# A change to a kernel

A Trainium2 kernel in Tile. Each change is traced through the code before it is run; then its result is given, and at the end why.

## The reference

~~~python
import numpy as np
import jax
import jax.numpy as jnp
def _softmax(x, axis=-1):
    return jax.nn.softmax(x, axis=axis)
def _gelu(x):
    return jax.nn.gelu(x, approximate=True)
def _silu(x):
    return jax.nn.silu(x)
def _sigmoid(x):
    return jax.nn.sigmoid(x)
def _layernorm(x, axis=-1, eps=1e-05):
    m = jnp.mean(x, axis=axis, keepdims=True)
    v = jnp.var(x, axis=axis, keepdims=True)
    return (x - m) / jnp.sqrt(v + eps)
def _scatter_add(tgt, idx, src, axis=0):
    return tgt.at[idx].add(src)
def _segment_sum(src, seg, n):
    return jax.ops.segment_sum(src, seg, n)
kernel_name = 'mk_prb_d1_jaxref_r4_309c20'
def setup_inputs(seed: int=0):
    np.random.seed(seed)
    _w = jnp.asarray
    def _L0_attn_setup():
        import jax, jax.numpy as jnp
        import numpy as np
        B, T, C = (8, 256, 512)
        def wkv(time_decay, time_first, k, v):
            w = -jnp.exp(time_decay)
            u = time_first
            b, t, c = k.shape
            k_t = jnp.transpose(k, (1, 0, 2))
            v_t = jnp.transpose(v, (1, 0, 2))
            def step(carry, kv):
                p, q, o = carry
                kt, vt = kv
                no = jnp.maximum(o, u + kt)
                A = jnp.exp(o - no)
                Bc = jnp.exp(u + kt - no)
                y = (A * p + Bc * vt) / (A * q + Bc)
                no2 = jnp.maximum(w + o, kt)
                A2 = jnp.exp(w + o - no2)
                B2 = jnp.exp(kt - no2)
                return ((A2 * p + B2 * vt, A2 * q + B2, no2), y)
            init = (jnp.zeros((b, c), k.dtype), jnp.zeros((b, c), k.dtype), jnp.full((b, c), -1e+38, k.dtype))
            _, y = jax.lax.scan(step, init, (k_t, v_t))
            return jnp.transpose(y, (1, 0, 2))
        key = jax.random.key(seed)
        k1, k2, k3, k4, k5 = jax.random.split(key, 5)
        x = jax.random.normal(k1, (B, T, C), dtype=jnp.float32)
        W_rvk = jax.random.normal(k2, (3 * C, C), dtype=jnp.float32) / np.sqrt(C).astype(np.float32)
        W_out = jax.random.normal(k3, (C, C), dtype=jnp.float32) / np.sqrt(C).astype(np.float32)
        time_decay = jax.random.normal(k4, (C,), dtype=jnp.float32) * 0.1
        time_first = jax.random.normal(k5, (C,), dtype=jnp.float32) * 0.1
        return {'x': x, 'W_rvk': W_rvk, 'W_out': W_out, 'time_decay': time_decay, 'time_first': time_first}
    _L0_attn_in = _L0_attn_setup()
    def _L0_ffn_setup():
        import jax, jax.numpy as jnp
        import numpy as np
        B, S, H = (2, 512, 512)
        INTER = 256
        N_ROUTED = 8
        ZERO = 4
        TOTAL = N_ROUTED + ZERO
        TOP_K = 2
        SCALE = 1.5
        key = jax.random.key(seed)
        k0, k1, k2, k3, k4, k5 = jax.random.split(key, 6)
        w = 0.02
        return {'hidden_states': jax.random.normal(k0, (B, S, H), jnp.float32), 'classifier_w': jax.random.normal(k1, (TOTAL, H), jnp.float32) * w, 'e_score_correction_bias': jax.random.normal(k2, (TOTAL,), jnp.float32) * w, 'gate_w': jax.random.normal(k3, (N_ROUTED, INTER, H), jnp.float32) * w, 'up_w': jax.random.normal(k4, (N_ROUTED, INTER, H), jnp.float32) * w, 'down_w': jax.random.normal(k5, (N_ROUTED, H, INTER), jnp.float32) * w}
    _L0_ffn_in = _L0_ffn_setup()
    _d = {'L0_attn_x': _L0_attn_in['x'], 'L0_attn_W_rvk': _L0_attn_in['W_rvk'], 'L0_attn_W_out': _L0_attn_in['W_out'], 'L0_attn_time_decay': _L0_attn_in['time_decay'], 'L0_attn_time_first': _L0_attn_in['time_first'], 'L0_ffn_classifier_w': _L0_ffn_in['classifier_w'], 'L0_ffn_e_score_correction_bias': _L0_ffn_in['e_score_correction_bias'], 'L0_ffn_gate_w': _L0_ffn_in['gate_w'], 'L0_ffn_up_w': _L0_ffn_in['up_w'], 'L0_ffn_down_w': _L0_ffn_in['down_w']}
    _x0 = _d['L0_attn_x']
    _d['L0_attn_x'] = jax.random.normal(jax.random.fold_in(jax.random.key(seed), 1), (1, 2048, 512), dtype=_x0.dtype)
    del _x0
    return _d
def reference(L0_attn_x, L0_attn_W_rvk, L0_attn_W_out, L0_attn_time_decay, L0_attn_time_first, L0_ffn_classifier_w, L0_ffn_e_score_correction_bias, L0_ffn_gate_w, L0_ffn_up_w, L0_ffn_down_w):
    def _L0_attn_ref(x, W_rvk, W_out, time_decay, time_first):
        import jax, jax.numpy as jnp
        import numpy as np
        B, T, C = (8, 256, 512)
        def wkv(time_decay, time_first, k, v):
            w = -jnp.exp(time_decay)
            u = time_first
            b, t, c = k.shape
            k_t = jnp.transpose(k, (1, 0, 2))
            v_t = jnp.transpose(v, (1, 0, 2))
            def step(carry, kv):
                p, q, o = carry
                kt, vt = kv
                no = jnp.maximum(o, u + kt)
                A = jnp.exp(o - no)
                Bc = jnp.exp(u + kt - no)
                y = (A * p + Bc * vt) / (A * q + Bc)
                no2 = jnp.maximum(w + o, kt)
                A2 = jnp.exp(w + o - no2)
                B2 = jnp.exp(kt - no2)
                return ((A2 * p + B2 * vt, A2 * q + B2, no2), y)
            init = (jnp.zeros((b, c), k.dtype), jnp.zeros((b, c), k.dtype), jnp.full((b, c), -1e+38, k.dtype))
            _, y = jax.lax.scan(step, init, (k_t, v_t))
            return jnp.transpose(y, (1, 0, 2))
        rvk = jnp.einsum('btc,dc->btd', x, W_rvk)
        r, v, k = jnp.split(rvk, 3, axis=-1)
        y = jax.nn.sigmoid(r) * wkv(time_decay, time_first, k, v)
        return jnp.einsum('btc,dc->btd', y, W_out)
    def _L0_ffn_ref(hidden_states, classifier_w, e_score_correction_bias, gate_w, up_w, down_w):
        import jax, jax.numpy as jnp
        import numpy as np
        B, S, H = (2, 512, 512)
        INTER = 256
        N_ROUTED = 8
        ZERO = 4
        TOTAL = N_ROUTED + ZERO
        TOP_K = 2
        SCALE = 1.5
        x = hidden_states
        total = classifier_w.shape[0]
        n_routed = gate_w.shape[0]
        logits = jnp.einsum('bsh,eh->bse', x, classifier_w)
        probs = jax.nn.softmax(logits, axis=-1)
        biased = probs + e_score_correction_bias
        _, idx = jax.lax.top_k(biased, TOP_K)
        rw = jnp.take_along_axis(probs, idx, axis=-1) * SCALE
        w_full = jnp.sum(jax.nn.one_hot(idx, total, dtype=x.dtype) * rw[..., None], axis=-2)
        g = jnp.einsum('bsh,eih->bsei', x, gate_w)
        u = jnp.einsum('bsh,eih->bsei', x, up_w)
        act = jax.nn.silu(g) * u
        expert_out = jnp.einsum('bsei,ehi->bseh', act, down_w)
        out = jnp.einsum('bse,bseh->bsh', w_full[..., :n_routed], expert_out)
        out = out + x * jnp.sum(w_full[..., n_routed:], axis=-1, keepdims=True)
        return out
    x = L0_attn_x
    xn = _layernorm(x, axis=-1)
    x = x + _L0_attn_ref(xn, L0_attn_W_rvk, L0_attn_W_out, L0_attn_time_decay, L0_attn_time_first) + _L0_ffn_ref(xn, L0_ffn_classifier_w, L0_ffn_e_score_correction_bias, L0_ffn_gate_w, L0_ffn_up_w, L0_ffn_down_w)
    return x
~~~

## The kernel

This version passes the check below. Parts that the changes do not touch are left out, as marked.

~~~python
from contextlib import ExitStack
import numpy as np
import concourse.bass as bass
import concourse.tile as tile
from concourse import mybir
from concourse._compat import with_exitstack
from concourse.masks import make_identity, make_upper_triangular
F32 = mybir.dt.float32
BF16 = mybir.dt.bfloat16
I32 = mybir.dt.int32
U16 = mybir.dt.uint16
AF = mybir.ActivationFunctionType
ALU = mybir.AluOpType
AX = mybir.AxisListType
SP = mybir.EngineType.SP
P = 128
T = 2048
C = 512
CC = C // P
TB = 512
NTB = T // TB
NJ = TB // P
NT = T // P
E = 8
ET = 12
INTER = 256
IC = INTER // P
# ... lines 28 to 31 left out
MIXED = 2
GROUP = 32
TILES = 23
MIXED_AT = (3, 7)
MAX_TILES = 40
FAR = 8192.0
NV = 5
HALF = TB // 2
QW = 32
@with_exitstack
def layer(ctx: ExitStack, tc: tile.TileContext, x, w_rvk, w_out, decay, first, cls, ebias, gu, down, out):
    nc = tc.nc
    def pool(name, bufs, **kw):
        return ctx.enter_context(tc.tile_pool(name=name, bufs=bufs, **kw))
    const = pool("const", 1)
    keep = pool("keep", 1)
    xyp = pool("xy", 5)
# ... lines 49 to 52 left out
    small = pool("small", 2)
    kvp = pool("kv", 5)
# ... lines 55 to 61 left out
    ps_mm, ps_gu, ps_tr = (
        early.enter_context(tc.tile_pool(name=name, bufs=2, **psum)) for name in ("ps_mm", "ps_gu", "ps_tr")
    )
    banks = {}
    def change_banks():
        early.close()
        for name, n in (("gu", 1), ("p2", 1), ("p1", 2), ("p3", 1), ("pr", 1)):
            banks[name] = pool(f"ps_{name}", n, **psum)
    def bank(name, label, shape=(TB,)):
        return banks[name].tile([P, *shape], F32, tag=name, name=label)
    routing = ExitStack()
    rp = routing.enter_context(tc.tile_pool(name="route", bufs=1))
    xs = dram.tile([T, C], F32, tag="xs", name="xs")
    xt = {}
    def load_x(b):
        if b < 3:
            t = ewp.tile([P, NJ, C], F32, tag="gw", name=f"x{b}")
        else:
            t = xyp.tile([P, NJ, C], F32, tag="xy", name=f"x{b}")
        for j in range(NJ):
            i = b * NJ + j
            nc.sync.dma_start(t[:, j, :], x[i * P : (i + 1) * P, :])
            xt[i] = t[:, j, :]
    wrvk_sb = {}
    def load_w(n):
        wrvk_sb[n] = keep.tile([P, CC, C], F32, tag=f"wrvk{n}", name=f"wrvk{n}")
        nc.sync.dma_start(wrvk_sb[n], w_rvk[n])
    load_x(0)
    load_w(2)
    cls_sb = const.tile([P, CC, QW], F32, tag="cls", name="cls_sb")
# ... lines 92 to 97 left out
    bias_sb = const.tile([P, ET], F32, tag="bias", name="bias_sb")
    nc.sync.dma_start(bias_sb, ebias.partition_broadcast(P))
    wdec = const.tile([P, CC], F32, tag="wdec", name="wdec")
    nc.sync.dma_start(wdec, decay)
    first_sb = const.tile([P, CC], F32, tag="first", name="first_sb")
# ... lines 103 to 105 left out
    def store_xn(b):
        for j in range(NJ):
            i = b * NJ + j
            nc.sync.dma_start(xs[i * P : (i + 1) * P, :], xt[i])
    ones = const.tile([P, P], BF16, tag="ones", name="ones")
# ... lines 111 to 113 left out
    def begin_output():
        nc.gpsimd.tensor_copy(spare[:, 1:2], mx[:, 0:1])
        for b in range(NTB):
            bs = slice(b * TB, (b + 1) * TB)
            nc.gpsimd.dma_start(out[bs, :], x[bs, :])
        nc.gpsimd.dma_start(out[T:, :], blank)
    ident = const.tile([P, P], F32, tag="ident", name="ident")
    make_identity(nc, ident)
    eps_sb = const.tile([P, 2], F32, tag="eps", name="eps_sb")
    nc.gpsimd.memset(eps_sb[:, 0:1], EPS)
    halves = const.tile([P, 2, ET], F32, tag="halves", name="halves")
    by_half = ident.rearrange("p (t c e) -> p t c e", t=2, c=2)
    nc.gpsimd.tensor_add(halves, by_half[:, :, 0, :ET], by_half[:, :, 1, :ET])
    before = const.tile([P, P], BF16, tag="before", name="before")
    make_upper_triangular(nc, before, 1.0, diag=False)
    rank = const.tile([P, ET], F32, tag="rank", name="rank")
    for n in range(ET):
        nc.gpsimd.memset(rank[:, n : n + 1], float(ET - n))
    def iota(shape, pattern, cm, tag, dt, base=0):
        i32 = rp.tile([P, *shape], I32, tag=f"{tag}_i", name=f"{tag}_i")
        nc.gpsimd.iota(i32, pattern=pattern, base=base, channel_multiplier=cm)
        t = const.tile([P, *shape], dt, tag=tag, name=tag)
# ... lines 136 to 138 left out
    tiles128 = iota([MAX_TILES, 2], [[P, MAX_TILES], [0, 2]], 0, "tiles128", BF16)
    tiles_f = iota([MAX_TILES], [[P, MAX_TILES]], 0, "tiles_f", F32)
    number = iota([MIXED], [[1, MIXED]], 0, "number", F32, 1)
    expert = iota([E], [[1, E]], 0, "expert", F32)
    tok_j = iota([2, NT // 2, 2], [[0, 2], [2, NT // 2], [1, 2]], 0, "tok_j", BF16, 1)
    tok_p = iota([1], [[0, 1]], 1, "tok_p", F32)
    spare = iota([2], [[0, 2]], 1, "spare", F32, T + P)
    vals = rp.tile([P, 2, NT // 2, NV, 2], BF16, tag="vals", name="vals")
    nc.gpsimd.tensor_copy(vals[:, :, :, 0, :], tok_j)
    nc.gpsimd.tensor_copy(
        vals[:, :, :, 1, :], tok_p.unsqueeze(1).unsqueeze(2).to_broadcast([P, 2, NT // 2, 2])
    )
    one8 = rp.tile([P, E], F32, tag="one8", name="one8")
    nc.gpsimd.memset(one8, 1.0)
    hotb = rp.tile([P, NT + 1, E], BF16, tag="hotb", name="hotb")
    nc.gpsimd.memset(hotb[:, NT, :], 0.0)
    state = []
    for c in range(CC):
        s = const.tile([P, 5], F32, tag=f"state{c}", name=f"state{c}")
        nc.gpsimd.memset(s, 0.0)
        nc.gpsimd.memset(s[:, 0:1], O_INIT)
        state.append(s)
    nc.scalar.activation(eps_sb[:, 1:2], eps_sb[:, 0:1], AF.Sqrt)
    mv = const.tile([P, NT, 2], F32, tag="mv", name="mv")
    rstd = const.tile([P, NT], F32, tag="rstd", name="rstd")
# ... lines 164 to 207 stand in the diff
        for k in range(2):
            for q in range(4):
                t, h = q // 2, q % 2
                nc.tensor.matmul(
                    lg[q * QW : (q + 1) * QW, :],
                    cls_sb[:, 2 * h + k, :],
                    xnT[b][:, 2 * h + k, t * HALF : (t + 1) * HALF],
                    start=(k == 0),
                    stop=(k == 1),
                    tile_position=(0, q * QW),
                )
        lgs[b] = rows.tile([P, HALF], F32, tag="rb", name=f"lgs{b}")
        nc.scalar.copy(lgs[b], lg)
    def add_halves(b):
        block = pl[:, b * NJ : (b + 1) * NJ, :].rearrange("p (t j) e -> p t j e", t=2)
# ... lines 223 to 226 left out
    yT, kvr = {}, {}
    def project(b, c, parts=(("k", 2), ("v", 1), ("r", 0))):
        n = f"{b}_{c}"
        for name, m in parts:
            ps = ps_mm.tile([P, TB], F32, tag="mm", name=f"p{name}{n}")
            for k in range(CC):
                nc.tensor.matmul(
                    ps,
                    wrvk_sb[m][:, k, c * P : (c + 1) * P],
                    xnT[b][:, k, :],
# ... lines 237 to 241 left out
            t = (erp if name == "r" else kvp).tile([P, TB], F32, tag=name, name=f"{name}{n}")
            if name == "r":
                nc.scalar.activation(t, ps, AF.Exp, scale=-1.0)
            else:
                nc.scalar.copy(t, ps)
            kvr[b, c, name] = t
            yield
    def scan(b, c):
        n = f"{b}_{c}"
        s = state[c]
        w, cf = wdec[:, c : c + 1], cfac[:, c : c + 1]
        k = kvr[b, c, "k"]
        if c == 0:
            yT[b] = xyp.tile([P, CC, TB], F32, tag="xy", name=f"yT{b}")
        obv = wk1.tile([P, 3, TB + 1], F32, tag="obv", name=f"obv{n}")
        nc.vector.tensor_copy(obv[:, :, 0:1], s[:, 0:3].unsqueeze(2))
        o, bs, bvs = (obv[:, m, 0:TB] for m in range(3))
        o2, b2, bv = (obv[:, m, 1 : TB + 1] for m in range(3))
        nc.vector.tensor_tensor_scan(o2, w.to_broadcast([P, TB]), k, s[:, 0:1], ALU.add, ALU.max)
        a2 = wk1.tile([P, TB], F32, tag="a2", name=f"a2{n}")
        nc.vector.scalar_tensor_tensor(a2, o, w, o2, ALU.add, ALU.subtract)
        nc.vector.tensor_sub(b2, k, o2)
        yield
        nc.scalar.activation(a2, a2, AF.Exp)
        nc.scalar.activation(b2, b2, AF.Exp)
        yield
        v = kvr[b, c, "v"]
        sums = wk1.tile([P, 2, TB], F32, tag="sums", name=f"sums{n}")
        sq, sp = sums[:, 0, :], sums[:, 1, :]
        nc.vector.tensor_tensor_scan(sq, bs, a2, s[:, 3:4], ALU.add, ALU.mult)
        nc.vector.tensor_mul(bv, b2, v)
        nc.vector.tensor_tensor_scan(sp, bvs, a2, s[:, 4:5], ALU.add, ALU.mult)
        er = kvr[b, c, "r"]
        if b > 0:
            nc.scalar.activation(er, er, AF.Exp, scale=-1.0)
        den, num = sq, a2
        if b + 1 < NTB:
            nc.vector.tensor_copy(s[:, 0:3].unsqueeze(2), obv[:, :, TB : TB + 1])
            nc.vector.tensor_copy(s[:, 3:5].unsqueeze(2), sums[:, :, TB - 1 : TB])
        nc.vector.scalar_tensor_tensor(den, b2, cf, sq, ALU.mult, ALU.add)
        nc.vector.scalar_tensor_tensor(den, er, 1.0, den, ALU.add, ALU.mult)
        nc.vector.scalar_tensor_tensor(num, bv, cf, sp, ALU.mult, ALU.add)
        yield
        for hs in (slice(0, HALF), slice(HALF, TB)):
            nc.vector.reciprocal(den[:, hs], den[:, hs])
            if hs.start == 0:
                yield
        nc.vector.tensor_mul(yT[b][:, c, :], num, den)
        yield
    wsum = {}
    left, owed = {}, []
    def weights(m, k):
        return wrvk_sb[m][:, 2 * k : 2 * k + 2, :]
# ... lines 295 to 304 left out
    def r_weights(k, n):
        both = wrvk_sb[0][:, 2 * k : 2 * k + 2, :].rearrange("p k (q w n) -> p k q w n", q=2, w=2)
        return both[:, :, :, 1 - n, :]
    def sum_r_weights(first):
        if first:
            for n in (2, 3, 4):
                rsum[n] = sump.tile([P, 2, 2, P], F32, tag=f"R{n}", name=f"R{n}")
            rsum[1] = r_weights(0, 1)
            nc.vector.tensor_sub(rsum[3], r_weights(1, 1), r_weights(0, 1))
            nc.vector.tensor_sub(rsum[1], r_weights(0, 1), r_weights(0, 0))
        else:
            nc.vector.tensor_add(rsum[2], rsum[3], r_weights(0, 0))
            nc.vector.tensor_sub(rsum[4], r_weights(1, 0), rsum[2])
# ... lines 318 to 354 left out
    def seven(b, c):
# ... lines 356 to 359 left out
        def place(pool_, name):
            kvr[b, c, name] = pool_.tile([P, TB], F32, tag=name, name=f"{name}{n}")
            return kvr[b, c, name]
        def multiply(ps, m, begin, end):
            a, w = factors(b, m)
            for k in range(2):
                nc.tensor.matmul(
# ... lines 367 to 371 left out
                    skip_group_check=True,
                )
        def add(dst, src):
# ... lines 375 to 420 left out
        nc.scalar.copy(k[:, HALF:], p1[:, :HALF])
        yield
        multiply(p3, 3, False, True)
        nc.scalar.copy(more[:, :HALF], p3[:, :HALF])
        owe(lambda: add(v, more))
        next_sums((4,))
        yield
    def sevens(b, c, with_r):
        n = f"{b}_{c}"
        t, ps = {}, {}
        def place(pool_, name, c_, role):
            t[role] = kvr[b, c_, name] = pool_.tile([P, TB], F32, tag=name, name=f"{name}{b}_{c_}")
            return t[role]
        def at(m):
            which = {2: "p2", 3: "p3", 5: "p3"}.get(m, "p1")
            if with_r and which != "p2":
# ... lines 437 to 440 left out
                return ps["pr"][:, h * HALF : (h + 1) * HALF]
            if m in (1, 2, 5):
                ps[which] = bank(which, f"{which}{'r' if with_r else ''}_{n}")
            return ps[which][:, :HALF]
        def multiply(m):
            dst = at(m)
# ... lines 447 to 453 left out
            for k in range(2):
                nc.tensor.matmul(
# ... lines 456 to 460 left out
                    skip_group_check=True,
# ... lines 462 to 467 left out
        pool_, k_at, v_at = (erp, ("r", c + 1), ("r", c)) if with_r else (kvp, ("k", c), ("v", c))
        def m1():
            src = multiply(1)
            nc.scalar.copy(place(pool_, *k_at, "k")[:, :HALF], src)
        def m6():
            src = multiply(6)
            nc.scalar.copy(place(pool_, *v_at, "v")[:, :HALF], src)
        def m5():
            src = multiply(5)
            t["more"] = five.tile([P, TB], F32, tag="more", name=f"more{'r' if with_r else ''}{n}")
            nc.scalar.copy(t["more"][:, HALF:], src)
        def m2():
            src = multiply(2)
            owe(lambda: nc.vector.tensor_add(t["k"][:, :HALF], t["k"][:, :HALF], src))
        def m7():
            src = multiply(7)
            nc.scalar.copy(t["v"][:, HALF:], src)
        def m4():
            src = multiply(4)
            nc.scalar.copy(t["k"][:, HALF:], src)
        def m3():
            src = multiply(3)
            nc.scalar.copy(t["more"][:, :HALF], src)
            owe(lambda: nc.vector.tensor_add(t["v"], t["v"], t["more"]))
        return {1: m1, 2: m2, 3: m3, 4: m4, 5: m5, 6: m6, 7: m7}, next_sums
    def pair(b, c):
        A, _ = sevens(b, c, False)
        B, next_sums = sevens(b, c + 1, False)
        R, _ = sevens(b, c, True)
        order = "A1 A5 R1 A6 A2 R5 A7 A3 R6 A4 B1 R2 B5 B6 R7 B3 B7 R3 B2 B4 R4".split()
        done = set()
        for name in order:
            while owed and owed[0][0] <= clock[0]:
                owed.pop(0)[1]()
            {"A": A, "B": B, "R": R}[name[0]][int(name[1])]()
            done.add(name)
# ... lines 504 to 508 left out
    clock = [0]
    def owe(work):
        owed.append((clock[0] + 2, work))
    def emit_owed(force=False):
        while owed and (force or not head):
            owed.pop(0)[1]()
    head = True
    units = [(b, c) for b in range(NTB) for c in range(CC)]
    LEAD = 2
    def whole(gen):
# ... lines 519 to 525 stand in the diff
            yield from seven(*units[u])
        change_banks()
        for b in range(1, NTB):
            for c in range(0, CC, 2):
                yield from pair(b, c)
        emit_owed()
    products = all_products()
# ... lines 533 to 541 stand in the diff
    for _ in range(26):
# ... lines 543 to 550 stand in the diff
        else:
# ... lines 552 to 560 stand in the diff
    def wide(tag, n=1):
        shape = [P, NT, ET] if n == 1 else [P, n, NT, ET]
        return rp.tile(shape, F32, tag=tag, name=tag)
    def narrow(tag):
        return rp.tile([P, NT], F32, tag=tag, name=tag)
    def per_expert(a):
        return a.unsqueeze(2).to_broadcast([P, NT, ET])
    def per_tile(a, n=ET):
        return a.unsqueeze(1).to_broadcast([P, NT, n])
    mx = narrow("mx")
    nc.vector.tensor_reduce(mx, pl, AX.X, ALU.max)
    probs = wide("probs")
    nc.vector.tensor_tensor(probs, pl, per_expert(mx), ALU.subtract)
# ... lines 574 to 577 left out
    nc.vector.tensor_reduce(sm, probs, AX.X, ALU.add)
    nc.vector.reciprocal(sm, sm)
    nc.vector.tensor_tensor(probs, probs, per_expert(sm), ALU.mult)
    biased = wide("biased")
    nc.vector.tensor_tensor(biased, probs, per_tile(bias_sb), ALU.add)
    hot = wide("hot", 2)
    def best(n):
        top = narrow("top")
        nc.vector.tensor_reduce(top, biased, AX.X, ALU.max)
        h = hot[:, n]
        nc.vector.tensor_tensor(h, biased, per_expert(top), ALU.is_equal)
        nc.vector.tensor_tensor(h, h, per_tile(rank), ALU.mult)
        at = narrow("at")
        nc.vector.tensor_reduce(at, h, AX.X, ALU.max)
        nc.vector.tensor_tensor(h, h, per_expert(at), ALU.is_equal)
    best(0)
    nc.vector.scalar_tensor_tensor(biased, hot[:, 0], LOW, biased, ALU.mult, ALU.add)
    best(1)
    nc.vector.tensor_add(hotb[:, :NT, :], hot[:, 0, :, :E], hot[:, 1, :, :E])
    fill(9)
    pc = ps_o.tile([P, NT + 1, E], F32, tag="o", name="pc")
    nc.tensor.matmul(
        pc, ones, hotb[:, NT, :].unsqueeze(1).to_broadcast([P, NT + 1, E]), start=True, stop=False
    )
    for j in range(NT):
        nc.tensor.matmul(
            pc[:, j + 1 :, :],
            ones,
            hotb[:, j, :].unsqueeze(1).to_broadcast([P, NT - j, E]),
# ... lines 607 to 609 left out
    nc.tensor.matmul(pc, before, hotb, start=False, stop=True)
    hot8 = rp.tile([P, 2, NT, E], F32, tag="hot8", name="hot8")
    nc.vector.tensor_copy(hot8, hot[:, :, :, :E])
    real = rp.tile([P, 2, NT], F32, tag="real", name="real")
    nc.vector.tensor_reduce(real, hot8, AX.X, ALU.add)
    far = rp.tile([P, 2, NT], F32, tag="far", name="far")
    nc.vector.tensor_scalar(far, real, -FAR, FAR, ALU.mult, ALU.add)
    nc.vector.tensor_tensor(hot, hot, probs.unsqueeze(1).to_broadcast([P, 2, NT, ET]), ALU.mult)
    wts = rp.tile([P, 2, NT], F32, tag="wts", name="wts")
    nc.vector.tensor_reduce(wts, hot[:, :, :, :E], AX.X, ALU.add)
# ... lines 620 to 625 left out
    def narrow8(tag, dt=F32):
        return rp.tile([P, E], dt, tag=tag, name=tag)
    sum_first_weights()
    up_i = narrow8("up_i", I32)
    nc.vector.tensor_scalar(up_i, pc[:, NT, :], GROUP - 1.0, 0.0, ALU.add, ALU.max)
    split_i = const.tile([P, 2, E], I32, tag="split_i", name="split_i")
    nc.vector.tensor_single_scalar(split_i[:, 0, :], up_i, 2 * T - P, ALU.bitwise_and)
    nc.vector.tensor_single_scalar(split_i[:, 1, :], up_i, P - GROUP, ALU.bitwise_and)
    split = rp.tile([P, 2, E], F32, tag="split", name="split")
    nc.vector.tensor_copy(split, split_i)
# ... lines 636 to 643 stand in the diff
    nc.vector.scalar_tensor_tensor(cand, rest_places, 0.0, taken[:, 1, :], ALU.is_gt, ALU.subtract)
    nc.vector.tensor_tensor_scan(turns[:, 0, :], one8, cand, 0.0, ALU.mult, ALU.add)
    nc.vector.scalar_tensor_tensor(taken[:, 0, :], turns[:, 0, :], float(MIXED), cand, ALU.is_le, ALU.mult)
    need = narrow8("need")
    nc.vector.tensor_sub(need, cand, taken[:, 0, :])
    nc.vector.scalar_tensor_tensor(need, need, float(P), whole_places, ALU.mult, ALU.add)
    ends = narrow8("ends")
    nc.vector.tensor_tensor_scan(ends, one8, need, float(MIXED * P), ALU.mult, ALU.add)
    base = narrow8("base")
    nc.vector.tensor_sub(base, ends, need)
    pos = rp.tile([P, NT, E], F32, tag="pos", name="pos")
    nc.vector.tensor_tensor(pos, pc[:, :NT, :], per_tile(base, E), ALU.add)
    there = rp.tile([P, 2, E], F32, tag="there", name="there")
    nc.vector.scalar_tensor_tensor(there[:, 0, :], turns[:, 0, :], -1.0, taken[:, 0, :], ALU.add, ALU.mult)
    nc.vector.scalar_tensor_tensor(
        there[:, 1, :], turns[:, 1, :], -GROUP / P, taken[:, 1, :], ALU.add, ALU.mult
    )
    mixed = narrow8("mixed")
    nc.vector.tensor_add(mixed, taken[:, 0, :], taken[:, 1, :])
# ... lines 663 to 666 left out
    nc.vector.scalar_tensor_tensor(here, there[:, 0, :], float(P), here, ALU.mult, ALU.subtract)
    moved = rp.tile([P, NT, E], F32, tag="moved", name="moved")
    nc.vector.tensor_tensor(moved, pc[:, :NT, :], per_tile(whole_places, E), ALU.is_ge)
    nc.vector.tensor_tensor(moved, moved, per_tile(here, E), ALU.mult)
    nc.vector.tensor_add(pos, pos, moved)
    picked = rp.tile([P, 2, NT, E], F32, tag="picked", name="picked")
    nc.vector.tensor_tensor(
        picked, hot8, pos.unsqueeze(1).to_broadcast([P, 2, NT, E]), ALU.mult
    )
    slot = rp.tile([P, 2, NT], F32, tag="slot", name="slot")
    nc.vector.tensor_reduce(slot, picked, AX.X, ALU.add)
    slot_i = const.tile([P, 2, NT], I32, tag="slot_i", name="slot_i")
    nc.vector.tensor_copy(slot_i, slot)
    low_i = rp.tile([P, 2, NT], I32, tag="low_i", name="low_i")
    nc.vector.tensor_single_scalar(low_i, slot_i, P - 1, ALU.bitwise_and)
    low = rp.tile([P, 2, NT], BF16, tag="low", name="low")
    nc.vector.tensor_copy(low, low_i)
    high_b = rp.tile([P, 2, NT], BF16, tag="high_b", name="high_b")
    nc.vector.tensor_sub(far, far, low)
    nc.vector.tensor_add(high_b, far, slot)
    def place_tiles():
        later = rp.tile([P, MAX_TILES, E - 1], F32, tag="later", name="later")
        nc.vector.tensor_tensor(
            later,
            tiles_f.unsqueeze(2).to_broadcast([P, MAX_TILES, E - 1]),
            ends[:, : E - 1].unsqueeze(1).to_broadcast([P, MAX_TILES, E - 1]),
            ALU.is_ge,
        )
        which = rp.tile([P, MAX_TILES + 1], F32, tag="which", name="which")
        nc.vector.tensor_reduce(which[:, :MAX_TILES], later, AX.X, ALU.add)
        nc.vector.tensor_scalar_mul(which[:, MAX_TILES:], ends[:, E - 1 :], 1.0 / P)
        which_i = const.tile([P, MAX_TILES + 1], I32, tag="which_i", name="which_i")
# ... lines 699 to 701 left out
    pi = ps_o.tile([P, NV, MAX_TILES], F32, tag="o", name="pi")
    fill(16)
# ... lines 704 to 706 left out
    tok0 = ewp.tile([P, H, NV, MAX_TILES, 2], BF16, tag="gw", name="tok0")
    tok1 = ewp.tile([P, H, NV, MAX_TILES, 2], BF16, tag="gw", name="tok1")
    lowhot = ewp.tile([P, NK // 2, P, 2], BF16, tag="gw", name="lowhot")
    for m, tok in enumerate((tok0, tok1)):
        ks = slice(m * H, (m + 1) * H)
        nc.vector.tensor_tensor(
            lowhot[:, ks],
            lane.unsqueeze(1).to_broadcast([P, H, P, 2]),
            in_pairs(low, m).unsqueeze(2).to_broadcast([P, H, P, 2]),
            ALU.is_equal,
        )
        hh = rp.tile([P, H, MAX_TILES, 2], BF16, tag="hh", name=f"hh{m}")
        nc.vector.tensor_tensor(
            hh,
            tiles128.unsqueeze(1).to_broadcast([P, H, MAX_TILES, 2]),
            in_pairs(high_b, m).unsqueeze(2).to_broadcast([P, H, MAX_TILES, 2]),
            ALU.is_equal,
        )
        nc.vector.tensor_tensor(
            tok,
            hh.unsqueeze(2).to_broadcast([P, H, NV, MAX_TILES, 2]),
            vals[:, m].unsqueeze(3).to_broadcast([P, H, NV, MAX_TILES, 2]),
            ALU.mult,
# ... lines 730 to 739 left out
        if m == 0:
            fill(2)
    which_i = place_tiles()
    emit(2)
    nc.vector.tensor_scalar_mul(wdec, wdec, -1.0)
    cfac = const.tile([P, CC], F32, tag="cfac", name="cfac")
    nc.vector.tensor_add(cfac, first_sb, wdec)
    nc.scalar.activation(cfac, cfac, AF.Exp)
    zero = rp.tile([P, 2, NT], F32, tag="zero", name="zero")
    nc.vector.tensor_reduce(zero, hot[:, :, :, E:], AX.X, ALU.add)
    zw = const.tile([P, NT], F32, tag="zw", name="zw")
    nc.vector.tensor_add(zw, zero[:, 0], zero[:, 1])
# ... lines 752 to 790 stand in the diff
        seq.insert(at, m)
    def column(i):
        return seq[i] if i < TILES else 0
    def is_mixed(i):
        return i < TILES and seq[i] < MIXED
    parts = [(i, h) for i in range(TILES) for h in range(1 + is_mixed(i))]
    ahead = [sum(p[0] < i for p in parts) for i in range(TILES + 1)]
    def gather(i, token=token_i):
        xg = gathered.tile([P, C], F32, tag="xg", name=f"xg{i}")
        nc.gpsimd.indirect_dma_start(
# ... lines 801 to 803 left out
            in_offset=bass.IndirectOffsetOnAxis(ap=token[:, column(i) : column(i) + 1], axis=0),
        )
        st.setdefault(i, {"w": [], "e": [], "d": []})["xg"] = xg
    def fetch(i, h=0, which=None):
        if which is None:
            k = column(i)
            which = owner_i[0:1, k, h : h + 1] if is_mixed(i) else which_i[0:1, k : k + 1]
        e = nc.values_load(
# ... lines 812 to 814 left out
            max_val=E - 1,
            skip_runtime_bounds_check_because="a sum of E - 1 comparisons, or a number of one expert",
        )
        w = ewp.tile([P, CC, 2 * INTER], F32, tag="gw", name=f"gw{i}_{h}")
        nc.sync.dma_start(w, gu[bass.ds(e, 1)].rearrange("o p c n -> p (o c) n"))
# ... lines 820 to 822 left out
    def fetch_down(i, h=0):
        d = ewp.tile([P, IC, C], F32, tag="dw", name=f"dw{i}_{h}")
# ... lines 825 to 831 left out
    def product(i, out_, lhs, rhs, c, last):
# ... lines 833 to 835 left out
        for g in range(P // GROUP):
            gs = slice(g * GROUP, (g + 1) * GROUP)
            nc.tensor.matmul(
                out_[gs],
                lhs[:, c, gs],
                rhs[g == P // GROUP - 1][:, c, :],
                start=(c == 0),
                stop=(c == last),
                tile_position=(0, g * GROUP),
            )
    def turn(i):
        pt = bank("gu", f"px{i}", (CC, P))
        for c in range(CC):
            nc.tensor.transpose(pt[:, c, :], st[i]["xg"][:, c * P : (c + 1) * P], ident)
        xgT = wk1.tile([P, CC, P], F32, tag="xgT", name=f"xgT{i}")
        nc.scalar.copy(xgT, pt)
        st[i]["xgT"] = xgT
    def flip(i):
        xp = wk1.tile([P, 2, C], U16, tag="xp", name=f"xp{i}")
        nc.scalar.copy(xp, st[i]["xg"].bitcast(U16).rearrange("p (c h) -> p h c", h=2))
# ... lines 856 to 858 left out
    def unite(i):
        xgT = wk1.tile([P, CC, P], F32, tag="xgT", name=f"xgT{i}")
        nc.scalar.copy(
# ... lines 862 to 865 left out
    def up(i, cs):
        if 0 in cs:
            st[i]["pg"] = bank("gu", f"pg{i}", (2, INTER))
        pg = st[i]["pg"]
        xgT, w = st[i]["xgT"], st[i]["w"]
        for c in cs:
# ... lines 872 to 874 left out
            rs = slice(c * P, (c + 1) * P)
# ... lines 876 to 883 left out
    def activate(i):
# ... lines 885 to 887 left out
        nc.vector.scalar_tensor_tensor(act, act, 1.0, pg[:, 0, :], ALU.add, ALU.mult)
# ... lines 889 to 892 left out
    def turn_act(i):
        pt = ps_o.tile([P, IC, P], F32, tag="o", name=f"pa{i}")
# ... lines 895 to 899 left out
    def finish(i, weight=wplace, to=to_i):
# ... lines 901 to 917 left out
        else:
            scatter(slice(0, P), to[:, k : k + 1])
        del st[i]
    held = []
    def scatter_held():
        while held:
            held.pop()()
# ... lines 925 to 943 left out
    def read_xn(b, js=range(NJ)):
        if b >= NTB - 2:
            t = ewp.tile([P, NJ, C], F32, tag="gw", name=f"xrows{b}")
        for j in js:
            i = b * NJ + j
# ... lines 949 to 953 left out
    def read_out(b):
        t = xyp.tile([P, NJ, C], F32, tag="xy", name=f"orows{b}")
        for j in range(NJ):
            i = b * NJ + j
            orows[i] = t[:, j, :]
            nc.sync.dma_start(orows[i], out[i * P : (i + 1) * P, :])
            nc.vector.scalar_tensor_tensor(
                orows[i], xrows[i], zw[:, i : i + 1], orows[i], ALU.mult, ALU.add
            )
    def accumulate():
        for n in added:
            nc.gpsimd.dma_start(out[n * P : (n + 1) * P, :], xrows[n], accum_op=ALU.add)
        added.clear()
    def attention(b, js=range(NJ)):
        for j in js:
            i = b * NJ + j
            if i >= (NTB - 2) * NJ - 2 and (j >= 2 if i in orows else j % 2 == 1):
# ... lines 971 to 973 left out
            if i == NT - 1:
                for h, ph in enumerate((po, bank("p3", "pw_last"))):
                    hs = slice(h * C // 2, (h + 1) * C // 2)
                    for c in range(CC):
                        nc.tensor.matmul(
                            ph[:, : C // 2],
                            yT[b][:, c, j * P : (j + 1) * P],
                            wout_sb[:, c, hs],
# ... lines 982 to 985 left out
                    nc.vector.tensor_add(orows[i][:, hs], orows[i][:, hs], ph[:, : C // 2])
                    nc.sync.dma_start(out[i * P : (i + 1) * P, hs], orows[i][:, hs])
# ... lines 988 to 1000 left out
            else:
                nc.vector.scalar_tensor_tensor(
                    xrows[i], xrows[i], zw[:, i : i + 1], po, ALU.mult, ALU.add
                )
                added.append(i)
                if j % 2 == 1 and i < (NTB - 2) * NJ - 2:
# ... lines 1007 to 1010 left out
    gather(0)
    gather(1)
    which_late = const.tile([P, 1], I32, tag="which_late", name="which_late")
    nc.gpsimd.tensor_copy(which_late[0:1, :], which_i[0:1, column(1) : column(1) + 1])
    gather(2)
    fetch(0)
    fetch(1, 0, which_late[0:1, 0:1])
    for i in range(2):
        fetch_down(i)
# ... lines 1020 to 1051 stand in the diff
        if m in after:
            b, j = after[m]
            group = attention(b, [j])
            plan(CC * m * one - 16, read_xn, b, [j])
            plan(CC * (m + 1) * one + 1, group)
        else:
            group = products
        for k in range(CC):
            plan((CC * m + k) * one, group)
    last = max(set(range(groups)) - set(after))
    plan(CC * (last + 1) * one + 1, products)
    spread = (total - 12) / TILES
    for i in range(TILES):
        plan(4 + spread * i, first_half, i, TILES)
        plan(4 + spread * (i + 0.6), second_half, i, TILES)
    plan(6 + spread * (TILES - 1), read_xn, NTB - 2)
    plan(7 + spread * TILES, read_xn, NTB - 1)
    plan(3 + spread * TILES, finish, TILES - 1)
    for _, work in sorted(table, key=lambda entry: entry[0]):
        todo = next(work, None)
# ... lines 1072 to 1075 left out
    count = nc.values_load(
        which_i[0:1, MAX_TILES : MAX_TILES + 1],
        min_val=0,
        max_val=MAX_TILES,
        skip_runtime_bounds_check_because="a sum of E counts of at most 16, with 4096 places in all",
    )
    with tc.If(count > TILES):
        with tc.For_i(TILES, MAX_TILES, 1) as i:
            cols = {}
            for name, a, dt in (
                ("which", which_i, I32), ("token", token_i, I32), ("to", to_i, I32), ("weight", wplace, F32)
            ):
                cols[name] = small.tile([P, 1], dt, tag=f"col_{name}", name=f"col_{name}")
                nc.vector.tensor_copy(cols[name], a[:, bass.ds(i, 1)])
            gather(TILES, cols["token"])
            fetch(TILES, 0, cols["which"][0:1, 0:1])
# ... lines 1092 to 1095 left out
            finish(TILES, cols["weight"], cols["to"])
# ... lines 1097 to 1102 left out
):
    import concourse.bacc as bacc
# ... lines 1105 to 1109 left out
    gate = arr(L0_ffn_gate_w).reshape(E, INTER, CC, P).transpose(0, 3, 2, 1)
    up = arr(L0_ffn_up_w).reshape(E, INTER, CC, P).transpose(0, 3, 2, 1)
    laid = {
        "x": arr(L0_attn_x).reshape(T, C),
        "w_rvk": arr(L0_attn_W_rvk).reshape(3, C, CC, P).transpose(0, 3, 2, 1),
        "w_out": rows(L0_attn_W_out),
        "decay": arr(L0_attn_time_decay).reshape(CC, P).T,
        "first": arr(L0_attn_time_first).reshape(CC, P).T,
        "cls": np.pad(rows(L0_ffn_classifier_w), ((0, 0), (0, 0), (0, QW - ET))),
        "ebias": arr(L0_ffn_e_score_correction_bias),
# ... lines 1120 to 1126 stand in the diff
        arrays[f"in_{name}_dram"] = a
        args.append(
            nc.dram_tensor(f"in_{name}_dram", a.shape, mybir.dt.from_np(a.dtype), kind="ExternalInput").ap()
        )
    args.append(nc.dram_tensor("out_0_dram", (T + P, C), F32, kind="ExternalOutput").ap())
    with tile.TileContext(nc) as tc:
        layer(tc, *args)
    r = run_bass_kernel_spmd(nc, [arrays], core_ids=[0])
    return r.results[0]["out_0_dram"][:T].reshape(1, T, C)
~~~

## The check

Each version is built for the chip and then run in the instruction-level simulator with its race detector on. The run must end, and the outputs must be finite and agree with the reference within bounds. A version can fail by a data race, a semaphore race, a deadlock, NaN or inf, wrong values, a read of memory that it has not written, or a refusal by the build. The simulator fills memory that was never written with NaN and refuses most reads of bytes that still belong to an earlier tile. Tile gives a tile its slot at its first write; tiles of one tag take their slots in the order in which the code first writes them, while other ready work may be reordered; a deadlock over slots is found when the kernel is built.

## Change 1, to the kernel above

~~~diff
--- before.py
+++ after.py
@@ -164,44 +164,66 @@
     shift = const.tile([P, NT], F32, tag="shift", name="shift")
     xnT = {}
     pl = ps_o.tile([P, NT, ET], F32, tag="o", name="pl")
-    def norm(b):
-        js = slice(b * NJ, (b + 1) * NJ)
-        for j in range(NJ):
+    def norm(b, js=range(NJ)):
+        n = len(js)
+        at = slice(b * NJ + js[0], b * NJ + js[0] + n)
+        tag = f"{b}_{js[0]}"
+        for j in js:
             i = b * NJ + j
             st = small.tile([P, 6], F32, tag="st", name=f"st{i}")
             nc.vector.bn_stats(st, xt[i])
             nc.vector.bn_aggr(mv[:, i, :], st)
-        var = mv[:, js, 1]
-        ve = small.tile([P, NJ], F32, tag="ve", name=f"ve{b}")
+        var = mv[:, at, 1]
+        ve = small.tile([P, n], F32, tag="ve", name=f"ve{tag}")
         nc.vector.tensor_scalar_add(ve, var, EPS)
-        sd = small.tile([P, NJ], F32, tag="sd", name=f"sd{b}")
+        sd = small.tile([P, n], F32, tag="sd", name=f"sd{tag}")
         nc.scalar.activation(sd, var, AF.Sqrt, bias=eps_sb[:, 0:1])
-        r0 = small.tile([P, NJ], F32, tag="r0", name=f"r0{b}")
+        r0 = small.tile([P, n], F32, tag="r0", name=f"r0{tag}")
         nc.vector.reciprocal(r0, sd)
-        sq = small.tile([P, NJ], F32, tag="sq", name=f"sq{b}")
+        sq = small.tile([P, n], F32, tag="sq", name=f"sq{tag}")
         nc.vector.tensor_mul(sq, r0, r0)
         nc.vector.tensor_mul(sq, sq, ve)
         nc.vector.tensor_scalar(sq, sq, -0.5, 1.5, ALU.mult, ALU.add)
-        nc.vector.tensor_mul(rstd[:, js], r0, sq)
-        nc.vector.scalar_tensor_tensor(shift[:, js], mv[:, js, 0], -1.0, rstd[:, js], ALU.mult, ALU.mult)
-        for j in range(NJ):
+        nc.vector.tensor_mul(rstd[:, at], r0, sq)
+        nc.vector.scalar_tensor_tensor(shift[:, at], mv[:, at, 0], -1.0, rstd[:, at], ALU.mult, ALU.mult)
+        for j in js:
             i = b * NJ + j
             t, r = xt[i], rstd[:, i : i + 1]
             if j % 2 == 0:
                 nc.vector.tensor_scalar(t, t, mv[:, i, 0:1], r, ALU.subtract, ALU.mult)
             else:
                 nc.scalar.activation(t, t, AF.Identity, bias=shift[:, i : i + 1], scale=r)
-        store_xn(b)
-    def turn_block(b):
-        xnT[b] = xyp.tile([P, CC, TB], F32, tag="xy", name=f"xnT{b}")
+        if js[-1] == NJ - 1:
+            store_xn(b)
+    def turn_block(b, js=range(NJ)):
+        if js[0] == 0:
+            xnT[b] = xyp.tile([P, CC, TB], F32, tag="xy", name=f"xnT{b}")
+        cols = slice(js[0] * P, (js[-1] + 1) * P)
         for c in range(CC):
             if c % 2 == 0:
-                pt = ps_tr.tile([P, TB], F32, tag="tr", name=f"pt{b}_{c}")
+                pt = ps_tr.tile([P, TB], F32, tag="tr", name=f"pt{b}_{c}_{js[0]}")
             else:
-                pt = ps_gu.tile([P, TB], F32, tag="gu", name=f"pt{b}_{c}")
-            for j in range(NJ):
+                pt = ps_gu.tile([P, TB], F32, tag="gu", name=f"pt{b}_{c}_{js[0]}")
+            for j in js:
                 nc.tensor.transpose(pt[:, j * P : (j + 1) * P], xt[b * NJ + j][:, c * P : (c + 1) * P], ident)
-            nc.scalar.copy(xnT[b][:, c, :], pt)
+            nc.scalar.copy(xnT[b][:, c, cols], pt[:, cols])
+    first_k = {}
+    def half_k(c, h):
+        if h == 0:
+            first_k[c] = ps_mm.tile([P, TB], F32, tag="mm", name=f"pk0_{c}")
+        hs = slice(h * HALF, (h + 1) * HALF)
+        for k in range(CC):
+            nc.tensor.matmul(
+                first_k[c][:, hs],
+                wrvk_sb[2][:, k, c * P : (c + 1) * P],
+                xnT[0][:, k, hs],
+                start=(k == 0),
+                stop=(k == CC - 1),
+                skip_group_check=True,
+            )
+        if h == 1:
+            kvr[0, c, "k"] = kvp.tile([P, TB], F32, tag="k", name=f"k0_{c}")
+            nc.scalar.copy(kvr[0, c, "k"], first_k[c])
     lgs = {}
     def logits(b):
         lg = ps_tr.tile([P, HALF], F32, tag="tr", name=f"lg{b}")
@@ -519,7 +541,7 @@
         for _ in gen:
             pass
     def all_products():
-        for name, m in (("k", 2), ("v", 1), ("r", 0)):
+        for name, m in (("v", 1), ("r", 0)):
             for u in range(LEAD):
                 yield from project(*units[u], ((name, m),))
         for u in range(LEAD, CC):
@@ -533,9 +555,9 @@
     def fill(n):
         for _ in range(n):
             next(products, None)
-    def emit(n):
+    def emit(n, at=0):
         for _ in range(n):
-            owed.pop(0)[1]()
+            owed.pop(at)[1]()
     manual = ExitStack()
     manual.enter_context(tc.manual_schedule())
     warm = ps_mm.tile([P, TB], F32, tag="mm", name="warm")
@@ -543,8 +565,13 @@
         nc.tensor.matmul(
             warm, ones, ones.unsqueeze(1).to_broadcast([P, TB // P, P]), start=True, stop=True
         )
-    norm(0)
-    turn_block(0)
+    early_js, late_js = range(NJ // 2), range(NJ // 2, NJ)
+    norm(0, early_js)
+    turn_block(0, early_js)
+    norm(0, late_js)
+    half_k(0, 0)
+    half_k(1, 0)
+    turn_block(0, late_js)
     for b in range(NTB):
         if b + 1 < NTB:
             norm(b + 1)
@@ -552,9 +579,14 @@
             sum_weights()
             for n in range(1, 5):
                 sum_tokens(0, n)
-        fill(1 if b else 2)
+        if b == 0:
+            half_k(0, 1)
+        else:
+            fill(1)
         logits(b)
-        fill(1 if b else 3)
+        if b == 0:
+            half_k(1, 1)
+        fill(1)
         if b + 1 < NTB:
             turn_block(b + 1)
         add_halves(b)
@@ -636,8 +668,8 @@
     whole_places, rest_places = split[:, 0, :], split[:, 1, :]
     single = narrow8("single")
     nc.vector.tensor_single_scalar(single, rest_places, float(GROUP), ALU.is_equal)
-    turns = rp.tile([P, 2, E], F32, tag="turns", name="turns")
-    taken = rp.tile([P, 2, E], F32, tag="taken", name="taken")
+    turns = const.tile([P, 2, E], F32, tag="turns", name="turns")
+    taken = const.tile([P, 2, E], F32, tag="taken", name="taken")
     nc.vector.tensor_tensor_scan(turns[:, 1, :], one8, single, 0.0, ALU.mult, ALU.add)
     nc.vector.scalar_tensor_tensor(taken[:, 1, :], turns[:, 1, :], float(MIXED), single, ALU.is_le, ALU.mult)
     cand = narrow8("cand")
@@ -752,39 +784,42 @@
     nc.vector.tensor_scalar_mul(zw, zw, SCALE)
     pis = rp.tile([P, NV, MAX_TILES], F32, tag="pis", name="pis")
     nc.vector.tensor_copy(pis, pi)
-    token = rp.tile([P, MAX_TILES], F32, tag="token", name="token")
+    token = const.tile([P, MAX_TILES], F32, tag="token", name="token")
     nc.vector.scalar_tensor_tensor(token, pis[:, 0], float(P), pis[:, 1], ALU.mult, ALU.add)
     token_i = const.tile([P, MAX_TILES], I32, tag="token_i", name="token_i")
     nc.vector.tensor_scalar(token_i, token, -float(P), 0.0, ALU.add, ALU.max)
-    empty = rp.tile([P, MAX_TILES], F32, tag="empty", name="empty")
+    empty = const.tile([P, MAX_TILES], F32, tag="empty", name="empty")
     nc.vector.tensor_scalar(empty, token, float(P), spare[:, 0:1], ALU.is_lt, ALU.mult)
     to_i = const.tile([P, MAX_TILES], I32, tag="to_i", name="to_i")
     nc.vector.scalar_tensor_tensor(to_i, token, -float(P), empty, ALU.add, ALU.add)
     wplace = const.tile([P, MAX_TILES], F32, tag="wplace", name="wplace")
     nc.vector.tensor_add(wplace, pis[:, 3], pis[:, 4])
     nc.vector.tensor_add(wplace, wplace, pis[:, 2])
-    late = rp.tile([P, 1 + MIXED], F32, tag="late", name="late")
-    nc.vector.tensor_single_scalar(late[:, 0:1], tok_p, float(P - GROUP), ALU.is_ge)
-    nc.vector.tensor_add(late[:, 1:], token[:, :MIXED], empty[:, :MIXED])
-    nc.vector.tensor_scalar(late[:, 1:], late[:, 1:], spare[:, 0:1], late[:, 0:1], ALU.subtract, ALU.mult)
-    late_i = const.tile([P, MIXED], I32, tag="late_i", name="late_i")
-    nc.vector.tensor_scalar(late_i, late[:, 1:], spare[:, 0:1], -float(P), ALU.add, ALU.add)
-    turn8 = rp.tile([P, 2, E], F32, tag="turn8", name="turn8")
-    nc.vector.tensor_mul(turn8, turns, taken)
-    owns = rp.tile([P, MIXED, 2, E], F32, tag="owns", name="owns")
-    nc.vector.tensor_tensor(
-        owns,
-        turn8.unsqueeze(1).to_broadcast([P, MIXED, 2, E]),
-        number.unsqueeze(2).unsqueeze(3).to_broadcast([P, MIXED, 2, E]),
-        ALU.is_equal,
-    )
-    nc.vector.tensor_tensor(
-        owns, owns, expert.unsqueeze(1).unsqueeze(2).to_broadcast([P, MIXED, 2, E]), ALU.mult
-    )
-    owner = rp.tile([P, MIXED, 2], F32, tag="owner", name="owner")
-    nc.vector.tensor_reduce(owner, owns, AX.X, ALU.add)
-    owner_i = const.tile([P, MIXED, 2], I32, tag="owner_i", name="owner_i")
-    nc.vector.tensor_copy(owner_i, owner)
+    def mixed_tiles():
+        nonlocal late_i, owner_i
+        late = const.tile([P, 1 + MIXED], F32, tag="late", name="late")
+        nc.vector.tensor_single_scalar(late[:, 0:1], tok_p, float(P - GROUP), ALU.is_ge)
+        nc.vector.tensor_add(late[:, 1:], token[:, :MIXED], empty[:, :MIXED])
+        nc.vector.tensor_scalar(late[:, 1:], late[:, 1:], spare[:, 0:1], late[:, 0:1], ALU.subtract, ALU.mult)
+        late_i = const.tile([P, MIXED], I32, tag="late_i", name="late_i")
+        nc.vector.tensor_scalar(late_i, late[:, 1:], spare[:, 0:1], -float(P), ALU.add, ALU.add)
+        turn8 = const.tile([P, 2, E], F32, tag="turn8", name="turn8")
+        nc.vector.tensor_mul(turn8, turns, taken)
+        owns = const.tile([P, MIXED, 2, E], F32, tag="owns", name="owns")
+        nc.vector.tensor_tensor(
+            owns,
+            turn8.unsqueeze(1).to_broadcast([P, MIXED, 2, E]),
+            number.unsqueeze(2).unsqueeze(3).to_broadcast([P, MIXED, 2, E]),
+            ALU.is_equal,
+        )
+        nc.vector.tensor_tensor(
+            owns, owns, expert.unsqueeze(1).unsqueeze(2).to_broadcast([P, MIXED, 2, E]), ALU.mult
+        )
+        owner = const.tile([P, MIXED, 2], F32, tag="owner", name="owner")
+        nc.vector.tensor_reduce(owner, owns, AX.X, ALU.add)
+        owner_i = const.tile([P, MIXED, 2], I32, tag="owner_i", name="owner_i")
+        nc.vector.tensor_copy(owner_i, owner)
+    late_i = owner_i = None
     st = {}
     seq = list(range(MIXED, TILES))
     for m, at in enumerate(MIXED_AT):
@@ -1020,32 +1055,32 @@
         fetched["w"] += 1
         fetched["d"] += 1
     fill(4)
+    emit(3)
+    sum_r_weights(True)
     emit(1)
-    stages = [scan(*u) for u in units]
-    next(stages[0])
-    emit(2)
-    fill(4)
+    emit(1, 1)
+    sum_r_weights(False)
     emit(1)
-    sum_r_weights(True)
+    mixed_tiles()
     head = False
-    fill(4)
+    fill(8)
     turn(0)
     flip(1)
-    sum_r_weights(False)
-    DONE = 11 + 9 + 16 + 2 + 12
-    STEPS = 2 * 3 * CC + 11 * (CC - LEAD) + 21 * (len(units) - CC) // 2
-    UNIT = 17.05
+    stages = [scan(*u) for u in units]
+    DONE = 7 + 9 + 16 + 2 + 12
+    STEPS = 2 * 2 * CC + 11 * (CC - LEAD) + 21 * (len(units) - CC) // 2
+    UNIT = 16.85
     after = {10: (0, 0), 12: (0, 1), 16: (0, 2), 18: (0, 3), 28: (1, 0), 30: (1, 1), 37: (1, 2), 38: (1, 3)}
     groups = -(-(STEPS - DONE) // CC) + len(after)
     total = groups * 3.43 + TILES * 5.2
     table = []
     def plan(at, what, *args):
         table.append((at, iter([(what, *args)]) if args else what))
-    for at in (0, 2.5, 7, 8.5):
+    for at in (-1, 3, 5, 10, 12):
         plan(at, stages[0])
     for u in range(1, len(units)):
         for at in (0, 5, 7.5, 12, 14):
-            plan((u - 1) * UNIT + 9 + at, stages[u])
+            plan((u - 1) * UNIT + 12 + at, stages[u])
     plan(3, gather, 3)
     one = total / groups / CC
     for m in range(groups):
@@ -1120,7 +1155,7 @@
         "gu": np.concatenate([gate, up], axis=3),
         "down": arr(L0_ffn_down_w).reshape(E, C, IC, P).transpose(0, 3, 2, 1),
     }
-    nc = bacc.Bacc("TRN2", target_bir_lowering=False, num_devices=1, dynamic_dma_scratch_size=8192)
+    nc = bacc.Bacc("TRN2", target_bir_lowering=False, num_devices=1, dynamic_dma_scratch_size=4096)
     arrays, args = {}, []
     for name, a in laid.items():
         a = np.ascontiguousarray(a)
~~~

### Trace

1. Hunks in order.
 - `norm(b, js)`, `turn_block(b, js)`: half-block forms; tags st, ve, sd, r0, sq, tr, gu; `xnT[0]` columns in halves.
 - `half_k`: new; `first_k[c]` in `ps_mm` tag "mm", then `kvr[0, c, "k"]`.
 - `all_products`: k removed for units 0 and 1.
 - `emit(n, at)`: pops `owed` at an index.
 - Head: norm/turn in halves, four `half_k` calls, fewer `fill` steps for b = 0.
 - `turns`, `taken`, `token`, `empty`: from `rp` to `const`.
 - `mixed_tiles()`: late/owner work deferred, all in `const`.
 - Order before the plan: emits, `sum_r_weights`, scan start, `fill(8)`; `DONE`, `STEPS`, `UNIT`, stage times.
 - DMA scratch 8192 to 4096.

2. Half norm. For js = 0..1, `at = slice(0, 2)`, n = 2; for 2..3, `at = slice(2, 4)`. For a whole block b = 3, `at = slice(12, 16)`. `ve` is [P, 2] against `var = mv[:, at, 1]`, also two wide. `store_xn(b)` stores all four rows of xt, and runs only when `js[-1] == NJ - 1`, after the late half is normalised; the early half was already written. Closed.

3. Half turn. `cols` is 0:256 then 256:512. The transposes write `pt` at j*128 for those j, and only `pt[:, cols]` is copied. Names carry `js[0]`, so they differ. No unwritten PSUM column is read. Each transpose's clear affects bits, not data.

4. `half_k`: does the second half spoil the first? h = 0 completes k = 0..3 on columns 0..255. At h = 1, `start=(k == 0)` clears written bits over the whole 2 KiB bank. The PSUM page of the Trainium skill says only bits are cleared, not data. The first half is a finished sum and nothing adds to it again, so its values stand; columns 256..511 overwrite at k = 0 and add afterwards. Both c hold one "mm" slot each, two in all; `warm` has no later accessor. Between the two halves, b = 0 runs norm, sums, `half_k(0, 1)`, logits on "tr", `half_k(1, 1)`, and only then `fill(1)` asks for another "mm". The slot of `pk0_0` is free after its copy. Operands: `xnT[0][:, k, hs]` is written for hs by the matching `turn_block` before each call. `wrvk_sb[2]` comes from `load_w(2)`. Closed.

5. `kvr[0, 0, "k"]` and `kvr[0, 1, "k"]` are now written by `half_k`; the names `k0_0`, `k0_1` are no longer made by `project`, since its parts are v and r for u < 2. Closed.

6. `mixed_tiles`: `nonlocal late_i, owner_i` binds to `late_i = owner_i = None` in `layer`. It reads `token`, `empty`, `turns`, `taken` (now const), `tok_p`, `number`, `expert`, `spare` (`iota` returns const tiles). It runs before `fetch` of a mixed tile: `MIXED_AT` is (3, 7), and before it only columns for i = 0, 1 are fetched. Closed. Const growth is about 0.7 KiB against 4 KiB given back by the scratch; the Trainium skill does not say how small a scratch serves these DMAs.

7. Step counts. `fill` totals: b = 0 gives 1, b = 1..3 give 2 each, so 7; then 9, 16, 2, and 4 + 8 = 12. `DONE` = 46. Units 0, 1 give 16 steps, two sevens 22, so 38 before `change_banks`. `fill(4)` ends at step 38, so raw r weights are used up before `sum_r_weights(True)` rewrites `rsum[1]` in place. `fill(8)` then opens the banks and runs A1 through A3, R1 after both r sums. `turn(0)` finds `banks["gu"]`. Closed.

8. Is `owed` long enough for the emits? Before: 2 + 1 + 2 + 1 = 6. Now: 2 + 3 + 1 + 1 + 1 = 8, the seventh with index 1. The owes inside `seven` are partly left out; the count cannot be formed here.

9. Scan stages: five yields in `scan`, five entries for stage 0 (-1, 3, 5, 10, 12). Unit 1 begins at 12, equal to stage 0's last; `sorted` is stable and stage 0 was planned first, so unit 0 finishes first. Closed. R6 (pair step 9) now falls at 0, before the exp at 3, where it used to fall near 6.5. Its r tile is the sixth of that tag. With five buffers the scalar copy would wait for `r0_0`, whose last reader needs an exp behind it on the scalar queue. `erp`'s count is left out, so this remains possible only.

10. The plan's group count. `STEPS` = 2·2·4 + 11·2 + 21·12//2 = 16 + 22 + 126 = 164. 164 - 46 = 118; `-(-118 // 4)` = 30; plus `len(after)` = 8 gives `groups` = 38. Before the change: 24 + 22 + 126 = 172, minus 50 = 122, giving 31 + 8 = 39.
 `for m in range(groups)` now covers 0..37. First trip m = 0: products. m = 10: `attention(0, [0])`. Last trip m = 37: `attention(1, [2])`. The dictionary still holds `38: (1, 3)`. With 39 groups m = 38 was the last trip; with 38 it is never reached.

11. What follows? `plan(..., read_xn, 1, [3])` and the attention group of (1, 3) are made only inside `if m in after`. Products do not suffer: 38 - 7 = 31 product groups give 124 slots for 118 steps, and `last` = 36. But row tile i = 1·4 + 3 = 7 gets no `attention`. That call is what forms `xrows[7] * zw + po` and appends 7 to `added`. Rows 896..1023 of `out` keep x from `begin_output` plus the routed expert scatter, without the attention projection and the zero-expert term. Does something else cover tile 7? The remaining printed plans of `read_xn` are for blocks 2 and 3; lines 1072 to 1075 are left out, but the passing version already ran (1, 3) at m = 38, so covering it there as well would have added it twice or been redundant. The missing term is a normal-sized part of the output, finite, not noise.

12. Weighing. The head, PSUM halves and deferred tiles close. The r-slot order (step 9) and the `owed` length (step 8) stay open on unseen counts. The dropped plan entry is certain on every schedule: `groups` shrank to 38 while `after` still names 38. The run should end with finite outputs, wrong in rows 896..1023. Forecast: wrong values, with a slot deadlock as the lesser risk.

Verdict before the run: it gives wrong values (chance of passing: 7 in 100).

### Result

The version gave wrong values.

~~~text
output 0 (1, 2048, 512): relative error 1.122e-01 (under 2e-2 is asked for); farthest at (0, 1020, 287): 0.36087384819984436 for 3.672545909881592
~~~

## Trying a fix

Steps 10 and 11 found it: the farthest element, row 1020, lies in row tile 7, rows 896..1023, whose entry `38: (1, 3)` is out of reach at `groups` = 38. Both closing entries move down one, so the last two trips again take (1, 2) and (1, 3).

~~~diff
--- before.py
+++ after.py
@@ -1071,5 +1071,5 @@
     STEPS = 2 * 2 * CC + 11 * (CC - LEAD) + 21 * (len(units) - CC) // 2
     UNIT = 16.85
-    after = {10: (0, 0), 12: (0, 1), 16: (0, 2), 18: (0, 3), 28: (1, 0), 30: (1, 1), 37: (1, 2), 38: (1, 3)}
+    after = {10: (0, 0), 12: (0, 1), 16: (0, 2), 18: (0, 3), 28: (1, 0), 30: (1, 1), 36: (1, 2), 37: (1, 3)}
     groups = -(-(STEPS - DONE) // CC) + len(after)
     total = groups * 3.43 + TILES * 5.2
~~~

All eight keys now lie in 0..37. The other 30 trips give 120 product slots for the 118 remaining steps, and `last` = 35 adds one for the generator's end. Block 1's scans are planned to end near 127, well before trip 36 near 237. The late reads keep their earlier order. The remaining risk is a second numeric fault, such as the order of the popped `owed` work, hidden by the large error; it looks small. Chance of passing: 88 in 100.

The patched version passed the check.

The run confirms that all eight entries must lie below `groups`, and the head, the deferred tiles and the 4096 scratch pass with them; it was not run on a chip. The patch cures the fault and gives up no part of the change. It does not prove hunks singly. The keys of `after` are still written by hand, so the next change of `STEPS` or `DONE` can drop an entry again.

## Why change 1 failed

The rule comes from the code: every key of `after` must be below `groups`, since `for m in range(groups)` looks them up with `if m in after` and passes over any other in silence. Nothing in the code enforced it. The old counts, 172 steps less 50, gave 39 groups, which put the highest key on the last trip with no margin. A chip would return the same wrong rows, because the instructions are never emitted.

The trace in hindsight. Steps 10 and 11 decided it. One detail is false: step 4 lists the sums among what b = 0 runs between the halves, but `sum_weights()` and `sum_tokens` stand under the `else:` of `if b + 1 < NTB`, so they run only for b = 3. This does not alter the step's conclusion about the "mm" slots. The open doubts were the length of `owed` (step 8), the r slots (step 9, resting on `erp`'s unseen buffer count and a supposed five), and the smaller DMA scratch (step 6). The patched version keeps those lines and passed, so none fails the check; that pass does not show that the smaller scratch suffices on a chip. Step 11 inferred, rather than read, that the left-out lines 1072 to 1075 do not cover tile 7.

To carry over. When a change alters step counts that feed a computed loop bound, recompute the bound and compare it with every hand-written key looked up by the loop index, since a key at or past the bound drops its work silently.
